# Moving every fourth adjacency row-sum from the Scalar engine to the Vector engine, with new semaphore counts for row sums, row maxima and ring reuse

A Trainium2 kernel in raw Bass, reviewed for correctness before it was run.

## The reference

~~~python
import numpy as np
import jax
import jax.numpy as jnp
def _softmax(x, axis=-1):
    return jax.nn.softmax(x, axis=axis)
def _gelu(x):
    return jax.nn.gelu(x, approximate=True)
def _silu(x):
    return jax.nn.silu(x)
def _sigmoid(x):
    return jax.nn.sigmoid(x)
def _layernorm(x, axis=-1, eps=1e-05):
    m = jnp.mean(x, axis=axis, keepdims=True)
    v = jnp.var(x, axis=axis, keepdims=True)
    return (x - m) / jnp.sqrt(v + eps)
def _scatter_add(tgt, idx, src, axis=0):
    return tgt.at[idx].add(src)
def _segment_sum(src, seg, n):
    return jax.ops.segment_sum(src, seg, n)
kernel_name = 'mk_adj_preln_d2_adj_r2_b048bf'
def setup_inputs(seed: int=0):
    np.random.seed(seed)
    _w = jnp.asarray
    def _rec_inputs():
        import jax
        import jax.numpy as jnp
        _gk = jax.random.key(seed)
        x = -0.0002928 + 1 * jax.random.normal(jax.random.fold_in(_gk, 1), (2048, 256), jnp.float32)
        _a = jax.random.bernoulli(jax.random.fold_in(_gk, 2), 0.000976562, (2048, 2048))
        _a = jnp.logical_or(_a, jnp.swapaxes(_a, -1, -2))
        _a = jnp.logical_or(_a, jnp.eye(2048, dtype=bool))
        _af = _a.astype(jnp.float32)
        _af = _af * jax.random.uniform(jax.random.fold_in(_gk, 3), (2048, 2048), jnp.float32, 0.05, 0.00012207)
        adj = _af
        return (x, adj)
    x, adj = _rec_inputs()
    def _L0_gnn_setup():
        import jax, jax.numpy as jnp
        import numpy as np
        N = 4096
        INPUT_DIM = 256
        HIDDEN_DIM = 128
        def gcn_layer(adj, x, w):
            return jax.nn.relu(adj @ (x @ w))
        key = jax.random.key(seed)
        ks = jax.random.split(key, 8)
        scale = 0.05
        X = jax.random.normal(ks[0], (N, INPUT_DIM), dtype=jnp.float32)
        adj_ = jax.random.uniform(ks[1], (N, N), dtype=jnp.float32) / N
        dims = [(INPUT_DIM, HIDDEN_DIM), (HIDDEN_DIM, HIDDEN_DIM), (HIDDEN_DIM, HIDDEN_DIM // 2), (HIDDEN_DIM // 2, HIDDEN_DIM), (HIDDEN_DIM, HIDDEN_DIM), (HIDDEN_DIM, INPUT_DIM)]
        Ws = [jax.random.normal(ks[2 + i], d, dtype=jnp.float32) * scale for i, d in enumerate(dims)]
        return {'X': X, 'adj_': adj_, 'W1': Ws[0], 'W2': Ws[1], 'W3': Ws[2], 'W4': Ws[3], 'W5': Ws[4], 'W6': Ws[5]}
    _L0_gnn_all = _L0_gnn_setup()
    _L0_gnn_in = {k: v for k, v in _L0_gnn_all.items() if k in ('W1', 'W2', 'W3', 'W4', 'W5', 'W6')}
    del _L0_gnn_all
    def _L1_gnn_setup():
        import jax, jax.numpy as jnp
        import numpy as np
        N = 4096
        IN_F = 256
        OUT_F = 256
        key = jax.random.key(seed)
        k1, k2, k3 = jax.random.split(key, 3)
        x = jax.random.normal(k1, (N, IN_F), dtype=jnp.float32)
        adj = jax.random.uniform(k2, (N, N), dtype=jnp.float32)
        W = jax.random.normal(k3, (IN_F, OUT_F), dtype=jnp.float32) * 0.1
        return {'x': x, 'adj': adj, 'W': W}
    _L1_gnn_all = _L1_gnn_setup()
    _L1_gnn_in = {k: v for k, v in _L1_gnn_all.items() if k in ('W',)}
    del _L1_gnn_all
    return {'x': x, 'adj': adj, 'L0_gnn_W1': _L0_gnn_in['W1'], 'L0_gnn_W2': _L0_gnn_in['W2'], 'L0_gnn_W3': _L0_gnn_in['W3'], 'L0_gnn_W4': _L0_gnn_in['W4'], 'L0_gnn_W5': _L0_gnn_in['W5'], 'L0_gnn_W6': _L0_gnn_in['W6'], 'L1_gnn_W': _L1_gnn_in['W']}
def reference(x, adj, L0_gnn_W1, L0_gnn_W2, L0_gnn_W3, L0_gnn_W4, L0_gnn_W5, L0_gnn_W6, L1_gnn_W):
    import jax
    import jax.numpy as jnp
    def _L0_gnn_ref(X, adj_, W1, W2, W3, W4, W5, W6):
        import jax, jax.numpy as jnp
        import numpy as np
        N = 4096
        INPUT_DIM = 256
        HIDDEN_DIM = 128
        def gcn_layer(adj, x, w):
            return jax.nn.relu(adj @ (x @ w))
        z = gcn_layer(adj_, X, W1)
        z = gcn_layer(adj_, z, W2)
        z = gcn_layer(adj_, z, W3)
        z = gcn_layer(adj_, z, W4)
        z = gcn_layer(adj_, z, W5)
        z = gcn_layer(adj_, z, W6)
        return z
    def _L1_gnn_ref(x, adj, W):
        import jax, jax.numpy as jnp
        import numpy as np
        N = 4096
        IN_F = 256
        OUT_F = 256
        n = adj.shape[0]
        adj_hat = adj + jnp.eye(n, dtype=adj.dtype)
        degree = adj_hat.sum(axis=1)
        d_inv_sqrt = degree ** (-0.5)
        adj_norm = d_inv_sqrt[:, None] * adj_hat * d_inv_sqrt[None, :]
        return jax.nn.relu(adj_norm @ x @ W)
    h = jnp.maximum(_layernorm(x, axis=-1), 0.0)
    x = x + _L0_gnn_ref(h, adj, L0_gnn_W1, L0_gnn_W2, L0_gnn_W3, L0_gnn_W4, L0_gnn_W5, L0_gnn_W6)
    h = jnp.maximum(_layernorm(x, axis=-1), 0.0)
    x = x + _L1_gnn_ref(h, adj, L1_gnn_W)
    return x
_drawn_inputs = setup_inputs
def setup_inputs(seed=0):
    import zlib
    import numpy as np
    out = dict(_drawn_inputs(seed))
    spreads = {}
    factors = {'L0_gnn_W1': 8.0,
     'L0_gnn_W2': 8.0,
     'L0_gnn_W3': 8.0,
     'L0_gnn_W4': 8.0,
     'L0_gnn_W5': 8.0,
     'L0_gnn_W6': 8.0}
    for name, (base, spread) in spreads.items():
        noise = np.random.default_rng([zlib.crc32(name.encode()), seed]).standard_normal(out[name].shape)
        drawn = base * np.exp(spread * noise) if base else spread * noise
        out[name] = jnp.asarray(drawn.astype(out[name].dtype))
    for name, factor in factors.items():
        out[name] = (out[name] * factor).astype(out[name].dtype)
    return out
~~~

## The kernel before

This version passed the check below.

Parts that the change does not touch are left out, as marked.

~~~python
from contextlib import ExitStack
import concourse.bass as bass
from concourse import mybir
P = 128
F32 = mybir.dt.float32
F16 = mybir.dt.float16
I32 = mybir.dt.int32
ALU = mybir.AluOpType
ACT = mybir.ActivationFunctionType
AX = mybir.AxisListType
RMAX = bass.bass_isa.ReduceOp.max
EXPONENT = 0x7F800000
TINY = 1e-30
TO_HALF = 2.0 ** -14
EPS = 1e-5
def adjacency_net(nc, x, adj, w1, w2, w3, w4, w5, w6, w7, out):
    N, D = x.shape
    NC = N // P
    H = w1.shape[1]
    Q = w3.shape[1]
    IT = 512
    G = N // IT
    CG = IT // P
    LN_BOUND = float(D) ** 0.5
    assert D == 2 * P and H == P and 2 * Q == P and NC == G * CG
    x_v = x.rearrange("(c p) f -> p c f", p=P)
    out_v = out.rearrange("(c p) f -> p c f", p=P)
    with ExitStack() as ctx:
        def sb(name, shape, dt):
            return ctx.enter_context(nc.sbuf_tensor(name, shape, dt))
        def sem(name):
            return ctx.enter_context(nc.semaphore(name))
        at_hi = sb("at_hi", [P, NC, N], F16)
        at_lo = sb("at_lo", [P, NC, N], F16)
        ring = sb("ring", [P, CG, N], F32)
        xs = sb("xs", [P, NC, D], F32)
        z_hi = sb("z_hi", [P, 2, NC, P], F16)
        z_lo = sb("z_lo", [P, 2, NC, P], F16)
        wts = sb("wts", [P, 5 * P + Q], F32)
        w6s = sb("w6s", [P, D], F32)
        w7s = sb("w7s", [P, 2, D], F32)
        zT = sb("zT", [P, IT], F32)
        eye = sb("eye", [P, P], F32)
        eye16 = sb("eye16", [P, P], F16)
        eye2 = sb("eye2", [P, Q], F32)
        ones = sb("ones", [P, P], F32)
        ones16 = sb("ones16", [P, 1], F16)
        stat = sb("stat", [P, CG, 6], F32)
        mv = sb("mv", [P, NC, 2], F32)
        var = sb("var", [P, NC], F32)
        half = sb("half", [P, NC], F32)
        rstd = sb("rstd", [P, NC], F32)
        nbias = sb("nbias", [P, NC], F32)
        rowsum = sb("rowsum", [P, NC], F32)
        rowmax = sb("rowmax", [P, NC], F32)
        t16 = sb("t16", [P, NC], F32)
        ainv = sb("ainv", [P, NC], F32)
        ascale = sb("ascale", [P, NC], F32)
        cnorm = sb("cnorm", [P, 8], F32)
        R = sb("R", [P, 1], F32)
        K = sb("K", [P, 8], F32)
        zmax = sb("zmax", [P, 8], F32)
        gmax = sb("gmax", [P, 8], F32)
        bnd = sb("bnd", [P, 8], F32)
        zinv = sb("zinv", [P, 8], F32)
        zmul = sb("zmul", [P, 8], F32)
        tab = sb("tab", [P, 8, NC], F32)
        dcol = sb("dcol", [P, NC], F32)
        dY = sb("dY", [P, NC], F32)
        dO = sb("dO", [P, NC], F32)
        wmax = sb("wmax", [P, 2], F32)
        wall = sb("wall", [P, 2], F32)
        winv = sb("winv", [P, 2], F32)
        wmul = sb("wmul", [P, 2], F32)
        ginv = sb("ginv", [P, 1], F32)
        gmul = sb("gmul", [P, 1], F32)
# ... lines 77 to 85 left out
        S = ring[:, 0, :]
        S16 = ring[:, 3, :].bitcast(F16).rearrange("p (s n) -> p s n", s=2)
        late = ring[:, 3, :].bitcast(F16)
        w7h = late[:, 0:4 * D].rearrange("p (s h n) -> p s h n", s=2, h=2)
        w6h = late[:, 4 * D:6 * D].rearrange("p (s n) -> p s n", s=2)
        gT = late[:, 6 * D:6 * D + 4 * IT].rearrange("p (h s n) -> p h s n", h=2, s=2)
        gsrc = (ring[:, 1, 0:IT], zT[:, :])
        x6 = ring[:, 0, 0:CG * D].rearrange("p (c f) -> p c f", c=CG)
        pT = ring[:, 1, 0:IT]
        tmp = ring[:, 1, IT:IT + CG * D].rearrange("p (c f) -> p c f", c=CG)
        y1 = ring[:, 2, :].bitcast(F16).rearrange("p (s c f) -> p s c f", s=2, c=NC)
        junk = z_lo[:, 1, :, :].rearrange("p c f -> p (c f)")
        acc = ctx.enter_context(nc.psum_tensor("acc", [P, G * IT], F32))
        work = ctx.enter_context(nc.psum_tensor("work", [P, G, IT], F32))
        work2 = work[:, 0:2, :].rearrange("p b n -> p (b n)").rearrange("p (c f) -> p c f", c=CG)
        last4 = [acc[:, 2 * IT:2 * IT + D], acc[:, 3 * IT:3 * IT + D], work[:, 2, 0:D], work[:, 3, 0:D]]
        x_in = [sem(f"x_in{g}") for g in range(G)]
        row_in = [sem(f"row_in{s}") for s in range(CG)]
        w_in = sem("w_in")
        w_late = sem("w_late")
        consts = sem("consts")
        eyes = sem("eyes")
        absw_done = sem("absw_done")
        norm_mm = sem("norm_mm")
        norm_read = sem("norm_read")
        dve_step = sem("dve_step")
        pool_step = sem("pool_step")
        ln_var = sem("ln_var")
        ln_pow = sem("ln_pow")
        ln_ready = sem("ln_ready")
        h_first = sem("h_first")
        h_done = sem("h_done")
        hT_mm = sem("hT_mm")
        hT_done = sem("hT_done")
        z_mm = sem("z_mm")
        z_act = sem("z_act")
        z_split = sem("z_split")
        abs_done = sem("abs_done")
        max_done = sem("max_done")
        a_scale = sem("a_scale")
        t_mm = sem("t_mm")
        a_hi = sem("a_hi")
        a_lo = sem("a_lo")
        acc_done = sem("acc_done")
        t_ready = sem("t_ready")
        z_scale = sem("z_scale")
        zmax1 = sem("zmax1")
        zmax_done = sem("zmax_done")
        gmax_done = sem("gmax_done")
        mid_mm = sem("mid_mm")
        mid_relu = sem("mid_relu")
        deg_dve = sem("deg_dve")
        deg_pool = sem("deg_pool")
        deg_split = sem("deg_split")
        deg_mm = sem("deg_mm")
        deg_sum = sem("deg_sum")
        deg_pow = sem("deg_pow")
        wmax_done = sem("wmax_done")
        w_split = sem("w_split")
        g_hi = sem("g_hi")
# ... lines 146 to 153 left out
        WDMAS = 6
        WARM = (12, 5, 2)
        block = ctx.enter_context(nc.Block())
        def hT_places(g):
            return (hT[:, CG * g:CG * g + CG, :],
                    acc[:, (g % 2) * 2 * IT:(g % 2 + 1) * 2 * IT].rearrange("p (c n) -> p c n", c=CG))
        @block.sync
        def _(sp):
            def load_x(g):
                sp.dma_start(xs[:, CG * g:CG * g + CG, :], x_v[:, CG * g:CG * g + CG, :]).then_inc(x_in[g], 16)
            load_x(0)
            load_x(1)
            for dst, src in ((W1, w1.rearrange("(h p) n -> p h n", p=P)), (W2, w2), (W3, w3), (W5, w5),
                             (W4[0:Q, :], w4), (W4[Q:P, :], w4)):
                sp.dma_start(dst, src).then_inc(w_in, 16)
            load_x(2)
            load_x(3)
            for s in range(CG):
                sp.dma_start(ring[:, s, :], adj[s * P:(s + 1) * P, :]).then_inc(row_in[s], 16)
            sp.dma_start(w6s[:, :], w6).then_inc(w_late, 16)
            sp.dma_start(w7s[:, :, :], w7.rearrange("(h p) n -> p h n", p=P)).then_inc(w_late, 16)
            for g in range(1, G):
                for s in range(CG):
                    sp.wait_ge(t_mm, g * 16 + (4 * s - 12))
                    sp.wait_ge(abs_done, g * 4 + (s - 3))
                    sp.dma_start(ring[:, s, :], adj[g * IT + s * P:g * IT + (s + 1) * P, :]).then_inc(row_in[s], 16)
            stores = [CG * g for g in range(G)] + [NC - 2, NC - 1, NC]
            for c, d in zip(stores, stores[1:]):
                sp.wait_ge(o_done, d)
                sp.dma_start(out_v[:, c:d, :], xs[:, c:d, :]).then_inc(stored, 16)
            sp.wait_ge(stored, 16 * (len(stores) - 1))
        @block.gpsimd
        def _(pool):
            nc.gpsimd.memset(half[:, :], -0.5).then_inc(consts, 1)
            nc.gpsimd.memset(ones[:, :], 1.0).then_inc(consts, 1)
            nc.gpsimd.memset(eye[:, :], 0.0).then_inc(pool_step, 1)
            pool.wait_ge(pool_step, 1)
            nc.gpsimd.affine_select(out=eye[:, :], in_=eye[:, :], compare_op=ALU.not_equal, fill=1.0, base=0,
                                    pattern=[[-1, P]], channel_multiplier=1).then_inc(consts, 1)
            pool.wait_ge(consts, 3)
            for g in range(G):
                pool.wait_ge(ln_var, g + 1)
                c = slice(CG * g, CG * g + CG)
                nc.gpsimd.tensor_tensor(rstd[:, c], var[:, c], half[:, c], ALU.pow).then_inc(ln_pow, 1)
                pool.wait_ge(ln_pow, g + 1)
                nc.gpsimd.tensor_tensor(nbias[:, c], t16[:, c], rstd[:, c], ALU.mult).then_inc(ln_ready, 1)
            for b in range(NC):
                pool.wait_ge(abs_done, b + 1)
                nc.gpsimd.partition_all_reduce(rowmax[:, b:b + 1], rowsum[:, b:b + 1], P,
                                               RMAX).then_inc(max_done, 1)
            pool.wait_ge(zmax_done, 1)
            nc.gpsimd.partition_all_reduce(gmax[:, 1:2], zmax[:, 1:2], P, RMAX).then_inc(gmax_done, 1)
            pool.wait_ge(a_lo, 4 * NC)
            nc.gpsimd.memset(S[:, 0:N // 2], 0.0).then_inc(deg_pool, 1)
            for l in range(4):
                pool.wait_ge(zmax_done, l + 2)
                nc.gpsimd.partition_all_reduce(gmax[:, l + 2:l + 3], zmax[:, l + 2:l + 3], P,
                                               RMAX).then_inc(gmax_done, 1)
                if l == 0:
                    pool.wait_ge(wmax_done, 1)
                    nc.gpsimd.partition_all_reduce(wall[:, :], wmax[:, :], P, RMAX).then_inc(wmax_done, 1)
                if l == 3:
                    break
                first, count = ((0, 8), (8, 4), (12, 4))[l]
                with pool.Fori(first, first + count) as c:
                    for n, part in enumerate((at_hi, at_lo)):
                        pool.wait_ge(deg_pool, c * 2 + (n + 1))
                        nc.gpsimd.tensor_tensor(S[:, 0:N // 2], S[:, 0:N // 2], part[:, c, 0:N // 2],
                                                ALU.add).then_inc(deg_pool, 1)
            pool.wait_ge(deg_sum, 1)
            nc.gpsimd.tensor_tensor(dcol[:, :], t16[:, :], half[:, :], ALU.pow).then_inc(deg_pow, 1)
            pool.wait_ge(zmax_done, 6)
            nc.gpsimd.partition_all_reduce(gmax[:, 7:8], zmax[:, 7:8], P, RMAX).then_inc(gmax_done, 1)
            with pool.Fori(0, G) as g:
                pool.wait_ge(ln_var, g + (G + 1))
                nc.gpsimd.tensor_tensor(rstd[:, bass.ds(g * CG, CG)], var[:, bass.ds(g * CG, CG)],
                                        half[:, 0:CG], ALU.pow).then_inc(ln_pow, 1)
        @block.scalar
        def _(act):
            act.wait_ge(w_in, 16 * WDMAS)
            nc.scalar.activation(absw, wts[:, :], ACT.Abs).then_inc(absw_done, 1)
            def hi_1(g):
                act.wait_ge(z_scale, 1)
                act.wait_ge(z_mm, g + 1)
                nc.scalar.activation(z_hi[:, 0, CG * g:CG * g + CG, :], work[:, g, :].rearrange(
                    "p (c f) -> p c f", c=CG), ACT.Copy, scale=zmul[:, 1:2]).then_inc(z_act, 1)
            def row_sums(b, s):
                nc.scalar.activation(junk, ring[:, s, :], ACT.Abs,
                                     accum_out=rowsum[:, bass.ds(b, 1)]).then_inc(abs_done, 1)
            def hT_copy(g):
                act.wait_ge(hT_mm, g + 1)
                nc.scalar.activation(*hT_places(g), ACT.Relu).then_inc(hT_done, 1)
            act.wait_ge(ln_ready, 1)
            for k in range(CG):
                last = nc.scalar.activation(h_ln[:, k, :], xs[:, k, :], ACT.Identity, scale=rstd[:, k:k + 1],
                                            bias=nbias[:, k:k + 1])
            last.then_inc(h_first, 1)
            hT_copy(0)
            hT_copy(1)
            act.wait_ge(row_in[0], 16)
            row_sums(0, 0)
            act.wait_ge(row_in[1], 16)
            act.wait_ge(abs_done, 1)
            row_sums(1, 1)
            hT_copy(2)
            hi_1(0)
            hT_copy(3)
            hi_1(1)
            hi_1(2)
            hi_1(3)
            def adjacency_group(g, first=False, last=False):
                for s in range(CG):
                    t = (s + 1) % CG
                    def sums_ahead():
                        act.wait_ge(row_in[t], g * 16 + (16 if t else 32))
                        act.wait_ge(abs_done, g * CG + (s + 1))
                        row_sums(g * CG + (s + 1), t)
                    if not (first and s < 2) and not (last and t == 0):
                        sums_ahead()
                    act.wait_ge(a_scale, g * CG + (s + 1))
                    for q in range(4):
                        act.wait_ge(t_mm, g * 16 + (4 * s + q + 1))
                        nc.scalar.activation(at_hi[:, 4 * q:4 * q + 4, bass.ds(g * IT + s * P, P)],
                                             work[:, q, :].rearrange("p (c f) -> p c f", c=4), ACT.Copy,
                                             scale=ascale[:, bass.ds(g * CG + s, 1)]).then_inc(a_hi, 1)
                    if first and s == 1:
                        sums_ahead()
            adjacency_group(0, first=True)
            with act.Fori(1, G - 1) as g:
                adjacency_group(g)
            adjacency_group(G - 1, last=True)
            def z_bank(l, it, width):
                b = work[:, 0, :] if l == 5 else acc[:, bass.ds(it * IT, CG * width)]
                return b.rearrange("p (c f) -> p c f", c=CG)
            def hi(l, it, width, relu=False):
                act.wait_ge(z_mm, it + (4 * l + 1))
                if relu:
                    act.wait_ge(z_split, it + 4 * l)
                    nc.scalar.activation(tmp[:, :, 0:Q], z_bank(l, it, Q), ACT.Relu, scale=zmul[:, l + 1:l + 2]).then_inc(z_act, 1)
                else:
                    nc.scalar.activation(z_hi[:, l % 2, bass.ds(it * CG, CG), 0:width],
                                         z_bank(l, it, width), ACT.Copy,
                                         scale=zmul[:, l + 1:l + 2]).then_inc(z_act, 1)
            for l in range(1, 6):
                act.wait_ge(z_scale, l + 1)
                with act.Fori(0, G) as it:
                    if l == 4:
                        act.wait_ge(mid_mm, it + 1)
                        nc.scalar.activation(zT[:, :], work[:, it, :], ACT.Relu).then_inc(mid_relu, 1)
                    hi(l, it, Q if l == 2 else P, relu=l == 3)
            def g_high(h):
                nc.scalar.activation(gT[:, h, 0, :], gsrc[h], ACT.Copy).then_inc(g_hi, 1)
            act.wait_ge(deg_split, 2)
            act.wait_ge(w_split, 2)
            with act.Fori(0, G) as it:
                act.wait_ge(t_ready, it + (4 * 5 + 1))
                g_high(0)
                act.wait_ge(z_mm, it + (4 * 6 + 1))
                nc.scalar.activation(x6, work2, ACT.Relu, scale=s6[:, 0:1]).then_inc(x_relu, 1)
                act.wait_ge(ln_ready, it + (G + 1))
                act.wait_ge(z_split, it + 4 * 6)
                for c in range(CG):
                    k = it * CG + c
                    last = nc.scalar.activation(tmp[:, c, :], xs[:, k, :], ACT.Relu, scale=rstd[:, bass.ds(k, 1)],
                                                bias=nbias[:, bass.ds(k, 1)])
                last.then_inc(z_act, 1)
            act.wait_ge(z_split, 4 * 7)
            def result_relu(it):
                for c in range(CG):
                    act.wait_ge(gw_mm, it * CG + (c + 1))
                    nc.scalar.activation(tmp[:, c, :], last4[c], ACT.Relu,
                                         scale=dO[:, bass.ds(it * CG + c, 1)]).then_inc(o_relu, 1)
            for h in range(2):
                act.wait_ge(t_ready, 4 * 6 + h + 1)
# ... lines 328 to 340 left out
        def _(dve):
# ... lines 342 to 352 left out
            def scale_of(l, bound, target=TO_HALF):
                step(nc.vector.tensor_scalar(bnd[:, l:l + 1], bound, TINY, target, ALU.max, ALU.mult))
                step(nc.vector.tensor_scalar(zinv[:, l:l + 1].bitcast(I32), bnd[:, l:l + 1].bitcast(I32), EXPONENT,
                                             None, ALU.bitwise_and))
                step(nc.vector.reciprocal(zmul[:, l:l + 1], zinv[:, l:l + 1]))
            dve.wait_ge(consts, 3)
            nc.vector.tensor_copy(eye16[:, :], eye[:, :]).then_inc(eyes, 1)
            nc.vector.tensor_copy(ones16[:, :], ones[:, 0:1]).then_inc(eyes, 1)
            nc.vector.tensor_tensor(eye2[:, :], eye[:, 0:Q], eye[:, Q:P], ALU.add).then_inc(eyes, 1)
            def ln_stats(g):
                dve.wait_ge(x_in[g], 16)
# ... lines 364 to 369 left out
                c = slice(CG * g, CG * g + CG)
                nc.vector.tensor_scalar(t16[:, c], mv[:, c, 0], -1.0, None, ALU.mult)
                nc.vector.tensor_scalar(var[:, c], mv[:, c, 1], EPS, None, ALU.add).then_inc(ln_var, 1)
            def ln_apply(g):
                dve.wait_ge(ln_ready, g + 1)
                for k in range(CG * g, CG * g + CG):
                    last = nc.vector.tensor_scalar(h_ln[:, k, :], xs[:, k, :], rstd[:, k:k + 1], nbias[:, k:k + 1],
                                                   ALU.mult, ALU.add)
                last.then_inc(h_done, 1)
            def lo_1(g):
# ... lines 380 to 388 left out
            dve.wait_ge(norm_mm, 1)
            nc.vector.tensor_reduce(cnorm[:, 4:5], work[:, 2, 0:P], AX.X, ALU.max).then_inc(norm_read, 1)
            ln_apply(1)
            ln_stats(3)
            ln_apply(2)
            ln_apply(3)
            for l, src in ((1, work[:, 3, 0:P]), (2, work[:, 3, P:2 * P]), (3, work[:, 3, 2 * P:2 * P + Q]),
                           (5, work[:, 3, 2 * P + Q:3 * P + Q])):
                last = nc.vector.tensor_reduce(cnorm[:, l:l + 1], src, AX.X, ALU.max)
            step(last)
            step(nc.vector.tensor_scalar(bnd[:, 0:1], cnorm[:, 1:2], LN_BOUND, None, ALU.mult))
            scale_of(1, bnd[:, 0:1])
            nc.vector.tensor_copy(bnd[:, 7:8], bnd[:, 0:1]).then_inc(z_scale, 1)
            def z1_maximum(h):
                nc.vector.tensor_reduce(zmax[:, 0:1] if h == 0 else zmax[:, 7:8],
                                        z_hi[:, 0, h * NC // 2:(h + 1) * NC // 2, :], AX.XY, ALU.max,
                                        apply_absolute_value=True).then_inc(zmax1, 1)
            def z_maximum(l, width):
                nc.vector.tensor_reduce(zmax[:, l:l + 1], z_hi[:, (l - 1) % 2, :, 0:width], AX.XY, ALU.max,
                                        apply_absolute_value=True).then_inc(zmax_done, 1)
            def block_scale(b, i, per, n=1):
                c = bass.ds(b, 1)
                dve.wait_ge(max_done, b + 1)
                loop_step(nc.vector.tensor_scalar(t16[:, c], rowmax[:, c], TINY, TO_HALF, ALU.max, ALU.mult), i, per,
                          2 * n - 1)
                loop_step(nc.vector.tensor_scalar(ainv[:, c].bitcast(I32), t16[:, c].bitcast(I32), EXPONENT, None,
                                                  ALU.bitwise_and), i, per, 2 * n)
                nc.vector.reciprocal(ascale[:, c], ainv[:, c]).then_inc(a_scale, 1)
            def low_halves(b, after=None, then=None):
                dve.wait_ge(a_scale, b + 1)
                for q in range(4):
                    dve.wait_ge(a_hi, b * 4 + (q + 1))
                    at = bass.ds(b * P, P)
                    nc.vector.scalar_tensor_tensor(
                        out=at_lo[:, 4 * q:4 * q + 4, at], in0=work[:, q, :].rearrange("p (c f) -> p c f", c=4),
                        scalar=ascale[:, bass.ds(b, 1)], in1=at_hi[:, 4 * q:4 * q + 4, at], op0=ALU.mult,
                        op1=ALU.subtract).then_inc(a_lo, 1)
                    if q == after:
                        then()
            def off_scales(dst, it, table, relu=False):
                t = table.unsqueeze(2).to_broadcast([P, CG, P])
                src = acc[:, bass.ds(it * IT, IT)].rearrange("p (c n) -> p c n", c=CG)
                d = dst[:, :].rearrange("p (c n) -> p c n", c=CG)
                if relu:
                    return nc.vector.scalar_tensor_tensor(out=d, in0=src, scalar=0.0, in1=t, op0=ALU.max,
                                                          op1=ALU.mult)
                return nc.vector.tensor_tensor(d, src, t, ALU.mult)
            def evacuate(l, it, relu):
                dve.wait_ge(acc_done, it + (4 * (l - 1) + 1))
                table = ainv[:, bass.ds(it * CG, CG)] if l == 1 else tab[:, l, bass.ds(it * CG, CG)]
                off_scales(pT if l == 4 else zT, it, table, relu).then_inc(t_ready, 1)
            def lo(l, it, width):
                dve.wait_ge(z_act, it + (4 * l + 1))
                c = bass.ds(it * CG, CG)
                if width == P:
                    dst = z_lo[:, l % 2, c, :]
                else:
                    dst = z_hi[:, l % 2, c, Q:P]
                src = work[:, 0, :] if l == 5 else acc[:, bass.ds(it * IT, CG * width)]
                nc.vector.scalar_tensor_tensor(
                    out=dst, in0=src.rearrange("p (c f) -> p c f", c=CG),
                    scalar=zmul[:, l + 1:l + 2], in1=z_hi[:, l % 2, c, 0:width], op0=ALU.mult,
                    op1=ALU.subtract).then_inc(z_split, 1)
            def take_scale(l):
                step(nc.vector.tensor_scalar(zinv[:, l:l + 1].bitcast(I32), bnd[:, l:l + 1].bitcast(I32), EXPONENT,
                                             None, ALU.bitwise_and))
                last = nc.vector.reciprocal(zmul[:, l:l + 1], zinv[:, l:l + 1])
                if l == 2:
                    step(last)
                    last = nc.vector.tensor_tensor(zmul[:, 2:3], zmul[:, 2:3], zinv[:, 1:2], ALU.mult)
                last.then_inc(z_scale, 1)
                step(nc.vector.tensor_scalar(tab[:, l, :], ainv[:, :], zinv[:, l:l + 1], None, ALU.mult))
            def next_scale(l):
                step(nc.vector.tensor_tensor(K[:, l + 1:l + 2], K[:, l + 1:l + 2], zinv[:, l:l + 1], ALU.mult))
# ... lines 463 to 466 left out
            def sum_chunk(j, done):
                for n, part in enumerate((at_hi, at_lo)):
                    dve.wait_ge(deg_dve, done + n)
                    nc.vector.tensor_tensor(S[:, N // 2:N], S[:, N // 2:N], part[:, j, N // 2:N],
                                            ALU.add).then_inc(deg_dve, 1)
            def first_bound():
                dve.wait_ge(gmax_done, 1)
                step(nc.vector.tensor_scalar(K[:, 2:3], cnorm[:, 2:3], zinv[:, 1:2], TO_HALF, ALU.mult, ALU.mult))
                step(nc.vector.tensor_scalar(K[:, 2:3], K[:, 2:3], gmax[:, 1:2], None, ALU.mult))
            def bounds():
                dve.wait_ge(max_done, NC)
                step(nc.vector.tensor_reduce(R[:, :], rowmax[:, :], AX.X, ALU.max))
                step(nc.vector.tensor_scalar(bnd[:, 2:3], R[:, 0:1], K[:, 2:3], TINY * TO_HALF, ALU.mult, ALU.max))
                take_scale(2)
                nc.vector.tensor_scalar(K[:, 3:4], cnorm[:, 3:4], R[:, 0:1], TO_HALF, ALU.mult, ALU.mult)
                nc.vector.tensor_scalar(K[:, 4:5], R[:, :], TO_HALF, None, ALU.mult)
                nc.vector.tensor_scalar(K[:, 6:7], R[:, :], TO_HALF, None, ALU.mult)
                step(nc.vector.tensor_scalar(K[:, 5:6], cnorm[:, 5:6], R[:, 0:1], TO_HALF, ALU.mult, ALU.mult))
                step(nc.vector.tensor_scalar(K[:, 5:6], K[:, 5:6], cnorm[:, 4:5], None, ALU.mult))
            lo_1(0)
            lo_1(1)
            block_scale(0, 0, 0)
            z1_maximum(0)
            lo_1(2)
            lo_1(3)
            low_halves(0, 0, lambda: block_scale(1, 0, 0))
            low_halves(1)
            block_scale(2, 0, 0)
            low_halves(2, 2, lambda: block_scale(3, 0, 0))
            low_halves(3, 2, lambda: block_scale(4, 0, 0))
            z1_maximum(1)
            dve.wait_ge(zmax1, 2)
            nc.vector.tensor_tensor(zmax[:, 1:2], zmax[:, 0:1], zmax[:, 7:8], ALU.max).then_inc(zmax_done, 1)
            with dve.Fori(1, G - 1) as g:
                for s in range(CG):
                    low_halves(g * CG + s, 2, lambda: block_scale(g * CG + (s + 1), g - 1, 2 * CG, s + 1))
                    if s == 1:
                        evacuate(1, g - 1, True)
            steps[0] += 2 * CG * (G - 2)
            for b in range(NC - CG, NC - 1):
                low_halves(b, 2, lambda: block_scale(b + 1, 0, 0))
                if b == NC - CG + 1:
                    evacuate(1, G - 2, True)
                    first_bound()
            bounds()
            low_halves(NC - 1)
            with dve.Fori(0, G - 1) as it:
                lo(1, it, P)
            evacuate(1, G - 1, True)
            lo(1, G - 1, P)
            dve.wait_ge(z_split, 4 * 2)
            def split(l, it):
                if l == 3:
                    dve.wait_ge(z_act, it + (4 * l + 1))
                    c = bass.ds(it * CG, CG)
                    loop_step(nc.vector.tensor_copy(z_hi[:, 1, c, 0:Q], tmp[:, :, 0:Q]), it, 1, 1)
                    nc.vector.tensor_tensor(z_hi[:, 1, c, Q:P], tmp[:, :, 0:Q], z_hi[:, 1, c, 0:Q],
                                            ALU.subtract).then_inc(z_split, 1)
                else:
                    lo(l, it, Q if l == 2 else P)
            def degrees():
                dve.wait_ge(deg_mm, NC // 2)
                step(nc.vector.tensor_tensor(t16[:, :], work[:, 3, 0:NC], ainv[:, :], ALU.mult))
                nc.vector.tensor_scalar(t16[:, :], t16[:, :], 1.0, None, ALU.add).then_inc(deg_sum, 1)
            def degree_scale():
                dve.wait_ge(deg_pow, 1)
                nc.vector.tensor_reduce(zmax[:, 7:8], dcol[:, :], AX.X, ALU.max).then_inc(zmax_done, 1)
                dve.wait_ge(gmax_done, 6)
                step(nc.vector.tensor_scalar(bnd[:, 6:7], gmax[:, 7:8], LN_BOUND, None, ALU.mult))
                scale_of(7, bnd[:, 6:7])
                nc.vector.tensor_scalar(dY[:, :], dcol[:, :], zmul[:, 7:8], None, ALU.mult)
                step(nc.vector.tensor_scalar(dO[:, :], dcol[:, :], zinv[:, 7:8], None, ALU.mult))
                step(nc.vector.tensor_scalar(dO[:, :], dO[:, :], ginv[:, :], winv[:, 1:2], ALU.mult, ALU.mult))
            def late_weights():
                dve.wait_ge(wmax_done, 2)
                step(nc.vector.tensor_scalar(winv[:, :], wall[:, :], TINY, TO_HALF, ALU.max, ALU.mult))
                step(nc.vector.tensor_scalar(winv[:, :].bitcast(I32), winv[:, :].bitcast(I32), EXPONENT, None,
                                             ALU.bitwise_and))
                nc.vector.reciprocal(wmul[:, :], winv[:, :])
                step(nc.vector.tensor_scalar(ginv[:, :], R[:, :], 1.0, 2.0, ALU.add, ALU.mult))
                step(nc.vector.tensor_scalar(ginv[:, :].bitcast(I32), ginv[:, :].bitcast(I32), EXPONENT, None,
                                             ALU.bitwise_and))
                nc.vector.reciprocal(gmul[:, :], ginv[:, :])
                step(nc.vector.tensor_scalar(s6[:, :], zinv[:, 6:7], ginv[:, :], winv[:, 0:1], ALU.mult, ALU.mult))
                nc.vector.tensor_scalar(tab[:, 6, :], ainv[:, :], gmul[:, 0:1], None, ALU.mult)
                for w, mul, halves in ((w6s[:, :], wmul[:, 0:1], w6h), (w7s[:, :, :], wmul[:, 1:2], w7h)):
                    step(nc.vector.tensor_scalar(w, w, mul, None, ALU.mult))
                    step(nc.vector.tensor_copy(halves[:, 0], w))
                    nc.vector.tensor_tensor(halves[:, 1], w, halves[:, 0], ALU.subtract).then_inc(w_split, 1)
            for l, first, count in ((2, 1, 3), (3, 10, 1), (4, 13, 1)):
                z_maximum(l, Q if l in (3, 4) else P)
                next_scale(l)
                if l == 2:
                    dve.wait_ge(w_late, 32)
                    nc.vector.tensor_reduce(wmax[:, 0:1], w6s[:, :], AX.X, ALU.max, apply_absolute_value=True)
                    nc.vector.tensor_reduce(wmax[:, 1:2], w7s[:, :, :], AX.XY, ALU.max,
                                            apply_absolute_value=True).then_inc(wmax_done, 1)
                    nc.vector.tensor_tensor(S[:, N // 2:N], at_hi[:, 0, N // 2:N], at_lo[:, 0, N // 2:N],
                                            ALU.add).then_inc(deg_dve, 1)
                with dve.Fori(0, G - 1) as it:
                    evacuate(l, it, relu=l == 2)
# ... lines 568 to 599 left out
            def x1_stats(it):
                c = slice(it * CG, it * CG + CG)
                dve.wait_ge(x_relu, it + 1)
                nc.vector.tensor_tensor(xs[:, c, :], xs[:, c, :], x6, ALU.add).then_inc(x1_done, 1)
                dve.wait_ge(x1_done, it + 1)
                for k in range(CG):
# ... lines 606 to 609 left out
                step(last)
                nc.vector.tensor_scalar(var[:, c], mv[:, c, 1], EPS, None, ALU.add).then_inc(ln_var, 1)
                dve.wait_ge(ln_pow, it + (G + 1))
                step(nc.vector.tensor_tensor(rstd[:, c], rstd[:, c], dY[:, c], ALU.mult))
# ... lines 614 to 630 left out
            def a_plus_i(it, h, per=2, parts=1):
# ... lines 632 to 634 left out
                for q in range(parts):
# ... lines 636 to 641 left out
                    nc.vector.scalar_tensor_tensor(out=dst[:, at], in0=work[:, h, at], scalar=gmul[:, 0:1],
                                                   in1=dst[:, at], op0=ALU.mult, op1=ALU.add).then_inc(t_ready, 1)
            def result(it):
                for c in range(CG):
                    dve.wait_ge(o_relu, it * CG + (c + 1))
                    k = bass.ds(it * CG + c, 1)
                    nc.vector.tensor_tensor(xs[:, k, :], xs[:, k, :], tmp[:, c:c + 1, :], ALU.add).then_inc(o_done, 1)
            with dve.Fori(0, G - 1) as it:
                for h in range(2):
# ... lines 651 to 661 left out
        def _(pe):
# ... lines 663 to 671 left out
            nc.tensor.matmul(work[:, 2, 0:P], ones[0:Q, :], absw[0:Q, 4 * P + Q:5 * P + Q], start=True,
                             stop=True).then_inc(norm_mm, 1)
            def ln_transposes(g):
                if g == 0:
# ... lines 676 to 706 left out
            def transposes(g, s, q):
                if q == 0:
                    pe.wait_ge(row_in[s], g * 16 + 16)
                for k in range(4):
                    n = (4 * q + k) * P
                    last = nc.tensor.transpose(work[:, q, k * P:(k + 1) * P], ring[:, s, n:n + P], eye[:, :])
                last.then_inc(t_mm, 1)
            for s in range(2):
                for q in range(4):
# ... lines 716 to 719 left out
                    transposes(0, s, q)
            def products(l, out_, j, i, first=False, last=False, n=IT):
                if l == 7:
                    zh, zl = z_hi[:, 0, j, :], z_lo[:, 0, j, :]
# ... lines 724 to 732 left out
                return nc.tensor.matmul(out_, zh, a, start=False, stop=last)
            def unit(l, out_, i, slots={}, z_count=None, after=None, js=range(NC)):
                for j in js:
                    if z_count and j % CG == 0:
# ... lines 737 to 746 left out
            def to_nodes(l, it, w, width):
# ... lines 748 to 751 left out
                last.then_inc(z_mm, 1)
            def halves_product(out_, h, c, w, start=True, stop=True):
                hi, lo = gT[:, h, 0, c * P:(c + 1) * P], gT[:, h, 1, c * P:(c + 1) * P]
                nc.tensor.matmul(out_, lo, w[:, 0], start=start, stop=False)
                nc.tensor.matmul(out_, hi, w[:, 1], start=False, stop=False)
                return nc.tensor.matmul(out_, hi, w[:, 0], start=False, stop=stop)
            def small_a(l, it):
# ... lines 759 to 764 left out
                elif l == 4:
                    pe.wait_ge(t_ready, it + (4 * 3 + 1))
                    nc.tensor.matmul(work[:, it, :], W4, pT[:, :], start=True, stop=True).then_inc(mid_mm, 1)
                elif l == 5:
                    pe.wait_ge(t_ready, it + (4 * 4 + 1))
# ... lines 770 to 778 left out
            def small_b(l, it):
                if l == 4:
# ... lines 781 to 784 left out
                    last.then_inc(z_mm, 1)
            def first_layer_unit(g, small=True, last=False):
                for h in range(2):
                    for j in range(NC):
# ... lines 789 to 826 left out
            def y_transposed(it):
# ... lines 828 to 834 left out
                last.then_inc(yt_mm, 1)
            def last_product(it, h, split=True, ready=None):
                if split:
                    pe.wait_ge(g_split, it * 2 + (4 + 1 + h))
# ... lines 839 to 870 left out
_INS = ["x", "adj", "L0_gnn_W1", "L0_gnn_W2", "L0_gnn_W3", "L0_gnn_W4", "L0_gnn_W5", "L0_gnn_W6", "L1_gnn_W"]
def kernel(**inputs):
# ... lines 873 to 878 left out
    for name in _INS:
        a = _np.ascontiguousarray(inputs[name])
        arrays[f"in_{name}"] = a
        args.append(nc.dram_tensor(f"in_{name}", a.shape, _mybir.dt.from_np(a.dtype), kind="ExternalInput").ap())
    out = nc.dram_tensor("out", arrays["in_x"].shape, _mybir.dt.float32, kind="ExternalOutput").ap()
# ... lines 884 to 886 left out
~~~

## The change

The Scalar engine computes the absolute row sum of every adjacency block while it also writes the high halves, so the change takes one block in four off it. The Vector engine sums the block in ring slot 3 in four 512-column pieces, slotted between the low-half quarters of two earlier blocks, and then folds the pieces into the block's `rowsum` column. `abs_done` now counts three blocks per group, and a new semaphore `dve_sums` counts five steps per group. GpSimd picks the matching semaphore for each block, and the ring reloads wait on `max_done`, which covers both kinds of sum.

~~~diff
--- before.py
+++ after.py
@@ -51,8 +51,9 @@
         half = sb("half", [P, NC], F32)
         rstd = sb("rstd", [P, NC], F32)
         nbias = sb("nbias", [P, NC], F32)
         rowsum = sb("rowsum", [P, NC], F32)
+        sums4 = sb("sums4", [P, 4], F32)
         rowmax = sb("rowmax", [P, NC], F32)
         t16 = sb("t16", [P, NC], F32)
         ainv = sb("ainv", [P, NC], F32)
         ascale = sb("ascale", [P, NC], F32)
@@ -120,8 +121,9 @@
         z_mm = sem("z_mm")
         z_act = sem("z_act")
         z_split = sem("z_split")
         abs_done = sem("abs_done")
+        dve_sums = sem("dve_sums")
         max_done = sem("max_done")
         a_scale = sem("a_scale")
         t_mm = sem("t_mm")
         a_hi = sem("a_hi")
@@ -174,9 +176,9 @@
             sp.dma_start(w7s[:, :, :], w7.rearrange("(h p) n -> p h n", p=P)).then_inc(w_late, 16)
             for g in range(1, G):
                 for s in range(CG):
                     sp.wait_ge(t_mm, g * 16 + (4 * s - 12))
-                    sp.wait_ge(abs_done, g * 4 + (s - 3))
+                    sp.wait_ge(max_done, g * 4 + (s - 3))
                     sp.dma_start(ring[:, s, :], adj[g * IT + s * P:g * IT + (s + 1) * P, :]).then_inc(row_in[s], 16)
             stores = [CG * g for g in range(G)] + [NC - 2, NC - 1, NC]
             for c, d in zip(stores, stores[1:]):
                 sp.wait_ge(o_done, d)
@@ -197,9 +199,12 @@
                 nc.gpsimd.tensor_tensor(rstd[:, c], var[:, c], half[:, c], ALU.pow).then_inc(ln_pow, 1)
                 pool.wait_ge(ln_pow, g + 1)
                 nc.gpsimd.tensor_tensor(nbias[:, c], t16[:, c], rstd[:, c], ALU.mult).then_inc(ln_ready, 1)
             for b in range(NC):
-                pool.wait_ge(abs_done, b + 1)
+                if b % CG == CG - 1:
+                    pool.wait_ge(dve_sums, (b // CG + 1) * 5)
+                else:
+                    pool.wait_ge(abs_done, b // CG * (CG - 1) + b % CG + 1)
                 nc.gpsimd.partition_all_reduce(rowmax[:, b:b + 1], rowsum[:, b:b + 1], P,
                                                RMAX).then_inc(max_done, 1)
             pool.wait_ge(zmax_done, 1)
             nc.gpsimd.partition_all_reduce(gmax[:, 1:2], zmax[:, 1:2], P, RMAX).then_inc(gmax_done, 1)
@@ -265,11 +270,11 @@
                 for s in range(CG):
                     t = (s + 1) % CG
                     def sums_ahead():
                         act.wait_ge(row_in[t], g * 16 + (16 if t else 32))
-                        act.wait_ge(abs_done, g * CG + (s + 1))
+                        act.wait_ge(abs_done, g * (CG - 1) + min(s + 1, CG - 1))
                         row_sums(g * CG + (s + 1), t)
-                    if not (first and s < 2) and not (last and t == 0):
+                    if t < CG - 1 and not (first and s < 2) and not (last and t == 0):
                         sums_ahead()
                     act.wait_ge(a_scale, g * CG + (s + 1))
                     for q in range(4):
                         act.wait_ge(t_mm, g * 16 + (4 * s + q + 1))
@@ -413,19 +418,31 @@
                           2 * n - 1)
                 loop_step(nc.vector.tensor_scalar(ainv[:, c].bitcast(I32), t16[:, c].bitcast(I32), EXPONENT, None,
                                                   ALU.bitwise_and), i, per, 2 * n)
                 nc.vector.reciprocal(ascale[:, c], ainv[:, c]).then_inc(a_scale, 1)
-            def low_halves(b, after=None, then=None):
+            def low_halves(b, hooks={}):
                 dve.wait_ge(a_scale, b + 1)
                 for q in range(4):
                     dve.wait_ge(a_hi, b * 4 + (q + 1))
                     at = bass.ds(b * P, P)
                     nc.vector.scalar_tensor_tensor(
                         out=at_lo[:, 4 * q:4 * q + 4, at], in0=work[:, q, :].rearrange("p (c f) -> p c f", c=4),
                         scalar=ascale[:, bass.ds(b, 1)], in1=at_hi[:, 4 * q:4 * q + 4, at], op0=ALU.mult,
                         op1=ALU.subtract).then_inc(a_lo, 1)
-                    if q == after:
-                        then()
+                    if q in hooks:
+                        hooks[q]()
+            def sum_part(g, k):
+                if k == 0:
+                    dve.wait_ge(row_in[CG - 1], g * 16 + 16)
+                nc.vector.tensor_reduce(sums4[:, k:k + 1], ring[:, CG - 1, k * IT:(k + 1) * IT], AX.X, ALU.add,
+                                        apply_absolute_value=True).then_inc(dve_sums, 1)
+                if k == 3:
+                    dve.wait_ge(dve_sums, g * 5 + 4)
+                    nc.vector.tensor_reduce(rowsum[:, bass.ds(g * CG + (CG - 1), 1)], sums4[:, :], AX.X,
+                                            ALU.add).then_inc(dve_sums, 1)
+            def group_hooks(g, s, scale):
+                return {1: {0: scale, 2: lambda: sum_part(g, 0), 3: lambda: sum_part(g, 1)},
+                        2: {0: lambda: sum_part(g, 2), 1: lambda: sum_part(g, 3), 3: scale}}.get(s, {0: scale})
             def off_scales(dst, it, table, relu=False):
                 t = table.unsqueeze(2).to_broadcast([P, CG, P])
                 src = acc[:, bass.ds(it * IT, IT)].rearrange("p (c n) -> p c n", c=CG)
                 d = dst[:, :].rearrange("p (c n) -> p c n", c=CG)
@@ -488,24 +505,27 @@
             block_scale(0, 0, 0)
             z1_maximum(0)
             lo_1(2)
             lo_1(3)
-            low_halves(0, 0, lambda: block_scale(1, 0, 0))
-            low_halves(1)
+            low_halves(0, {0: lambda: block_scale(1, 0, 0)})
+            low_halves(1, {2: lambda: sum_part(0, 0), 3: lambda: sum_part(0, 1)})
             block_scale(2, 0, 0)
-            low_halves(2, 2, lambda: block_scale(3, 0, 0))
-            low_halves(3, 2, lambda: block_scale(4, 0, 0))
+            sum_part(0, 2)
+            sum_part(0, 3)
+            low_halves(2, {0: lambda: block_scale(3, 0, 0)})
+            low_halves(3, {0: lambda: block_scale(4, 0, 0)})
             z1_maximum(1)
             dve.wait_ge(zmax1, 2)
             nc.vector.tensor_tensor(zmax[:, 1:2], zmax[:, 0:1], zmax[:, 7:8], ALU.max).then_inc(zmax_done, 1)
             with dve.Fori(1, G - 1) as g:
                 for s in range(CG):
-                    low_halves(g * CG + s, 2, lambda: block_scale(g * CG + (s + 1), g - 1, 2 * CG, s + 1))
+                    low_halves(g * CG + s, group_hooks(
+                        g, s, lambda: block_scale(g * CG + (s + 1), g - 1, 2 * CG, s + 1)))
                     if s == 1:
                         evacuate(1, g - 1, True)
             steps[0] += 2 * CG * (G - 2)
             for b in range(NC - CG, NC - 1):
-                low_halves(b, 2, lambda: block_scale(b + 1, 0, 0))
+                low_halves(b, group_hooks(G - 1, b - (NC - CG), lambda: block_scale(b + 1, 0, 0)))
                 if b == NC - CG + 1:
                     evacuate(1, G - 2, True)
                     first_bound()
             bounds()
~~~

## The check

The check is the build for the chip, then a run in the instruction-level simulator with its race detector on. The run must end, and the outputs must be finite and agree with the reference within bounds. The ways it can end:

A. it passes
B. a data race: two accesses to the same memory (SBUF, PSUM or DRAM) that nothing orders, a PSUM bank conflict among them
C. a semaphore race: a wait that different increments can meet, or an increment or clear that is not ordered with a wait and can change what the wait sees
D. deadlock or hang: instructions wait on each other for ever, whether the build finds the cycle, the simulator stops, or the run times out
E. NaN or inf turns up in an output or on the way
F. wrong values: finite, but they differ from the reference by more than the check allows
G. a read of memory that was never written or still holds another tile's data, or an access out of bounds
H. the build refuses the kernel: no space, an operand or instruction that the hardware rules do not allow, or a check of the builder such as low-precision accumulation
I. the chip stops the program with an error

## The review, before the run

**`abs_done` counts.** The Scalar engine now sums rows 0,1,2, 4,5,6, 8,9,10 and 12,13,14, which is 12 increments. GpSimd's `b // CG * (CG - 1) + b % CG + 1` gives 1,2,3, 4,5,6 and so on up to 12 for b=14. The Scalar engine's own guard on `junk`, `g * (CG - 1) + min(s + 1, CG - 1)`, equals the number of earlier sums in each case: group 0 has 2 then 3, group 1 has 4, 5, 6. Safe.

**`dve_sums` counts.** Each group adds four pieces and one fold. The fold waits for `g * 5 + 4` and GpSimd waits for `(b // CG + 1) * 5`. Only Vector increments it. Safe as counts.

**Reuse of `sums4`.** Piece 0 of group g+1 waits for the new row in slot 3. That DMA waits for `max_done` ≥ 4g+4, which follows GpSimd's wait for 5(g+1). The overwrite is ordered after the fold's read.

**Ring reuse.** The reload of slot s in group g waits for `max_done` ≥ 4g+s-3, the reduction of the previous occupant, and for its transposes through `t_mm`. GpSimd waited for the sum first, so Scalar and Vector reads are both covered.

**Slots, shapes, numerics.** Four pieces of `IT`=512 cover N=2048. `sums4` takes 16 bytes per partition. The absolute sum is fp32, and `rowsum` columns are disjoint. `loop_step` is still called twice per `block_scale`, in order s=0..3. No PSUM access is added.

**Blocking order on Vector, groups 0 to 2.** Group 0 finishes its fold before `low_halves(2, ...)` calls `block_scale(3)`. In the loop, the fold follows quarter 1 of s=2 and the scale of block 4g+3 follows quarter 3. Row 3 of group g needs only `t_mm` 16g and `max_done` 4g, both earlier. Safe.

**Blocking order on Vector, last group.** This is the place that deserves the least trust. The Trainium overview page says each engine runs its own instruction stream and meets the others only through semaphores, so a blocked wait stops everything behind it on that engine.

- In `for b in range(NC - CG, NC - 1)`, b takes 12, 13, 14.
- At b=13 (s=1) the hooks run `sum_part(3, 0)` and `sum_part(3, 1)`. `dve_sums` stands at 15+2=17.
- Straight after `low_halves(13, ...)`, the branch `if b == NC - CG + 1` runs `evacuate` and then `first_bound()`, which begins with `dve.wait_ge(gmax_done, 1)`.
- The first increment of `gmax_done` is GpSimd's reduction into `gmax[:, 1:2]`. It stands after the whole `for b in range(NC)` loop.
- That loop ends at b=15, where GpSimd waits `pool.wait_ge(dve_sums, (b // CG + 1) * 5)`, that is 20.
- The missing three increments come from `sum_part(3, 2)` and `sum_part(3, 3)`, the s=2 hooks inside `low_halves(14, ...)`. Those follow `first_bound()` in Vector's program.

Vector waits for GpSimd's `gmax_done`, and GpSimd waits for Vector's `dve_sums` to go from 17 to 20. No other engine increments either: the final wait `gmax_done` ≥ 6 equals GpSimd's 1+4+1 reductions.

Before the change GpSimd's b=15 wait was on `abs_done` 16. The Scalar engine produced that at s=2 of the last group, needing only `a_scale` 14 and earlier transposes, so `first_bound()` at b=13 was reachable. The change made that reduction depend on later Vector work and left `first_bound()` where it was. Moving it after `low_halves(14, ...)`, or placing the `gmax[:, 1:2]` reduction before GpSimd's b=15 step, would break the cycle.

Everything before this point appears ordered, so no race should be reported first.

Chances: A 3%, B 2%, C 1%, D 91%, E 0.5%, F 1%, G 0.5%, H 1%, I 0%.

Forecast: D.

## The result

The version deadlocked.

~~~text
DeadlockException: Deadlock detected!
simulate(): machine quiescent with 12 timeline(s) still parked — deadlock:
  core 0 I-105: parked on SemWait { wait: SyncWait { sync_type: semaphore, id: 157, ant_name: Some("o_done"), wait_mode: sem_ge_imm, wait_value: Some(4), wait_reg: None }, receive_overhead_ns: 0 }
  core 0 I-1463: parked on SemWait { wait: SyncWait { sync_type: semaphore, id: 139, ant_name: Some("gmax_done"), wait_mode: sem_ge_imm, wait_value: Some(1), wait_reg: None }, receive_overhead_ns: 7 }
  core 0 I-1465: parked on DeviceAcquire { device: Engine { engine: DVE, component: WAIT_STAGE }, role: OTHER, parts: DeviceParts { mask: 65535, mode: 0 } }
  core 0 I-1468: parked on DeviceAcquire { device: Engine { engine: DVE, component: WAIT_STAGE }, role: OTHER, parts: DeviceParts { mask: 65535, mode: 0 } }
  core 0 I-174: parked on SemWait { wait: SyncWait { sync_type: semaphore, id: 128, ant_name: Some("dve_sums"), wait_mode: sem_ge_imm, wait_value: Some(20), wait_reg: None }, receive_overhead_ns: 35 }
  core 0 I-176: parked on DeviceAcquire { device: Engine { engine: Pool, component: WAIT_STAGE }, role: OTHER, parts: DeviceParts { mask: 65535, mode: 0 } }
  core 0 I-178: parked on DeviceAcquire { device: Engine { engine: Pool, component: WAIT_STAGE }, role: OTHER, parts: DeviceParts { mask: 65535, mode: 0 } }
  core 0 I-180: parked on DeviceAcquire { device: Engine { engine: Pool, component: WAIT_STAGE }, role: OTHER, parts: DeviceParts { mask: 65535, mode: 0 } }
  core 0 I-182: parked on DeviceAcquire { device: Engine { engine: Pool, component: WAIT_STAGE }, role: OTHER, parts: DeviceParts { mask: 65535, mode: 0 } }
  core 0 I-184: parked on DeviceAcquire { device: Engine { engine: Pool, component: WAIT_STAGE }, role: OTHER, parts: DeviceParts { mask: 65535, mode: 0 } }
  core 0 I-3048: parked on SemWait { wait: SyncWait { sync_type: semaphore, id: 133, ant_name: Some("a_lo"), wait_mode: sem_ge_imm, wait_value: Some(57), wait_reg: None }, receive_overhead_ns: 12 }
  core 0 I-623: parked on SemWait { wait: SyncWait { sync_type: semaphore, id: 130, ant_name: Some("a_scale"), wait_mode: sem_ge_imm, wait_value: Some(16), wait_reg: None }, receive_overhead_ns: 4 }
  Core 0: PL waits for DVE, DVE waits for PL.
  The program has branches, so an instruction said to be still to come may never run.
  Core 0: PL is stuck at I-174 (PartitionAllReduce, kernel.py:207): dve_sums (Sem128) is 17 and must be >= 20. DVE I-1470 (TensorReduce, kernel.py:436) would add 1, but comes 4 instructions after I-1463, where DVE is stuck; 2 more instructions would add to it.
[cut]
~~~

## The repair

A later version passed the same check. Against the failing version:

~~~diff
--- before.py
+++ after.py
@@ -200,20 +200,21 @@
                 pool.wait_ge(ln_pow, g + 1)
                 nc.gpsimd.tensor_tensor(nbias[:, c], t16[:, c], rstd[:, c], ALU.mult).then_inc(ln_ready, 1)
             for b in range(NC):
                 if b % CG == CG - 1:
                     pool.wait_ge(dve_sums, (b // CG + 1) * 5)
                 else:
                     pool.wait_ge(abs_done, b // CG * (CG - 1) + b % CG + 1)
                 nc.gpsimd.partition_all_reduce(rowmax[:, b:b + 1], rowsum[:, b:b + 1], P,
                                                RMAX).then_inc(max_done, 1)
-            pool.wait_ge(zmax_done, 1)
-            nc.gpsimd.partition_all_reduce(gmax[:, 1:2], zmax[:, 1:2], P, RMAX).then_inc(gmax_done, 1)
+                if b == CG + 1:
+                    pool.wait_ge(zmax_done, 1)
+                    nc.gpsimd.partition_all_reduce(gmax[:, 1:2], zmax[:, 1:2], P, RMAX).then_inc(gmax_done, 1)
             pool.wait_ge(a_lo, 4 * NC)
             nc.gpsimd.memset(S[:, 0:N // 2], 0.0).then_inc(deg_pool, 1)
             for l in range(4):
                 pool.wait_ge(zmax_done, l + 2)
                 nc.gpsimd.partition_all_reduce(gmax[:, l + 2:l + 3], zmax[:, l + 2:l + 3], P,
                                                RMAX).then_inc(gmax_done, 1)
                 if l == 0:
                     pool.wait_ge(wmax_done, 1)
                     nc.gpsimd.partition_all_reduce(wall[:, :], wmax[:, :], P, RMAX).then_inc(wmax_done, 1)
~~~

## Why

**The two engines in code order.** On Vector, the first three blocks of the last group run in `for b in range(NC - CG, NC - 1)`, with b = 12, 13, 14.

- At b=13 the hooks run `sum_part(3, 0)` and `sum_part(3, 1)`.
- Next, `if b == NC - CG + 1` runs `evacuate(1, G - 2, True)` and then `first_bound()`, which opens with `dve.wait_ge(gmax_done, 1)`.
- Only after that comes b=14, whose hooks run `sum_part(3, 2)` and `sum_part(3, 3)`.

On GpSimd, the loop `for b in range(NC)` ends with b=15, which waits `pool.wait_ge(dve_sums, (b // CG + 1) * 5)`, that is 20. The reduction into `gmax[:, 1:2]`, the first increment of `gmax_done`, stands after that loop.

**The arithmetic.** Three full groups give `dve_sums` 3 × 5 = 15, and pieces 0 and 1 of group 3 make 17. Three increments are missing: pieces 2 and 3 and the fold. All three follow `first_bound()` in Vector's program.

So Vector holds the three increments GpSimd needs, and stands before them waiting for `gmax_done`. GpSimd holds that increment, and stands before it waiting for `dve_sums`.

**The message.** I-1463 is parked on `gmax_done` with value 1, and I-174 on `dve_sums` with value 20. The tool says "dve_sums (Sem128) is 17 and must be >= 20". It places I-1470, a TensorReduce, after I-1463 and adds that "2 more instructions would add to it". That is the count of three.

The other waits fit as consequences. `a_lo` 57 is the first quarter of block 14 (14 × 4 + 1), and `a_scale` 16 is the scale of block 15. Both come from Vector inside `low_halves(14, ...)`. `o_done` 4 belongs to the output stores.

**Why the earlier version ran.** GpSimd's b=15 step then waited for `abs_done` 16, which the Scalar engine supplied from row sums that did not lie behind `first_bound()`. The change moved the supplier to Vector, behind that wait. The wait on `gmax_done` and the place of the reduction that meets it are unchanged and wrong only in combination with it.

**The repair.** The one hunk moves the wait on `zmax_done` and the `gmax[:, 1:2]` reduction into the loop, under `if b == CG + 1`, so they run after b=5. `gmax_done` can now reach 1 long before b=15. `first_bound()` passes, b=14 delivers 18, 19 and 20, and GpSimd's last reduction goes through.

The new place creates no cycle. `zmax_done` 1 is raised on Vector after `low_halves(3, {0: lambda: block_scale(4, 0, 0)})`, and `block_scale(4)` needs `max_done` 5, which GpSimd gives at b=4. At b=5 that is already done. `block_scale(5)`, which follows on Vector, needs `max_done` 6, which the b=5 step raises before the moved wait. It is still the first increment of `gmax_done`, so the later counts stand.

This cures the cycle rather than hiding it, since no wait was removed or weakened. The new semaphore counts, the ring's wait on `max_done` and `sum_part` itself are untouched and were not at fault.

**Not settled.** The tool text is cut, and it names no engine for I-3048. Much of TensorE's code is left out. The failing run says nothing of what follows the stop; for that, only the repaired version's pass speaks.

## On a chip

The fault would hang a chip too: the two waits can never both be met, whatever the timing. The Trainium skill's page on debugging hangs lists an unsatisfiable set of semaphore waits as a cause, with `NRT_TIMEOUT` or status 1204 as the outcome. No chip run is shown.

## The review in hindsight

The forecast was right, and the tool confirms its numbers: `dve_sums` at 17 against 20, and Vector stopped at `gmax_done` 1. The deciding step was placing `first_bound()` in Vector's program between the s=1 hooks and the s=2 hooks of the last group, and then asking who supplies `gmax_done` and what that supplier waits for. Checking the counts alone would have passed the kernel, since every total is correct.

One flaw lies in the suggested cures. "placing the `gmax[:, 1:2]` reduction before GpSimd's b=15 step" gives only an upper limit. There is a lower one: the reduction waits for `zmax_done` 1, which Vector raises only after `block_scale(4, 0, 0)`, and that needs `max_done` 5 from GpSimd's b=4 step. Placed before b=4, the reduction would make a new cycle (not run). The repair's `b == CG + 1` lies inside both limits.

The account of the old version is also slightly loose: the last Scalar sum needed its row's DMA and `abs_done` 15 as well as `a_scale` 14. None of these lay behind `first_bound()`, so the conclusion stands.

## What to carry to other kernels

When work moves to another engine, the totals of its semaphores may be right while its position in the new engine's program is wrong. For each wait on the new semaphore, list what stands before the missing increments on the supplying engine, and follow every wait found there back to its own supplier. Look hardest at first and last groups that carry extra steps: here the steady loop was sound and only the extra `first_bound()` in the last group closed the cycle. When moving a step to break a cycle, find both the earliest and the latest place it may stand.
